# A change to a kernel

A Trainium2 kernel in Tile for eight cores. Each change is traced through the code before it is run; then its result is given, and at the end why.

## The reference

~~~python
import numpy as np
import jax
import jax.numpy as jnp
def _softmax(x, axis=-1):
    return jax.nn.softmax(x, axis=axis)
def _gelu(x):
    return jax.nn.gelu(x, approximate=True)
def _silu(x):
    return jax.nn.silu(x)
def _sigmoid(x):
    return jax.nn.sigmoid(x)
def _layernorm(x, axis=-1, eps=1e-05):
    m = jnp.mean(x, axis=axis, keepdims=True)
    v = jnp.var(x, axis=axis, keepdims=True)
    return (x - m) / jnp.sqrt(v + eps)
def _scatter_add(tgt, idx, src, axis=0):
    return tgt.at[idx].add(src)
def _segment_sum(src, seg, n):
    return jax.ops.segment_sum(src, seg, n)
kernel_name = 'mk_prb_d1_jaxref_r4_e6b66f'
def setup_float32(seed: int=0):
    np.random.seed(seed)
    _w = jnp.asarray
    def _L0_attn_setup():
        import jax, jax.numpy as jnp
        import numpy as np
        N_HEAD = 16
        R = 8
        THRESHOLD = 0.1
        def _causal_attention(Q, K, V):
            D = Q.shape[-1]
            scores = jnp.einsum('bhqd,bhkd->bhqk', Q, K) / jnp.sqrt(jnp.asarray(D, Q.dtype))
            T = Q.shape[2]
            causal = jnp.tril(jnp.ones((T, T), dtype=bool))
            scores = jnp.where(causal, scores, jnp.asarray(-jnp.inf, scores.dtype))
            probs = jax.nn.softmax(scores, axis=-1)
            return jnp.einsum('bhqk,bhkd->bhqd', probs, V)
        key = jax.random.key(0)
        k1, k2, k3 = jax.random.split(key, 3)
        B, T, C = (2, 512, 512)
        fused_dim = 3 * C
        x = jax.random.normal(k1, (B, T, C), dtype=jnp.float32)
        W_attn = jax.random.normal(k2, (fused_dim, C), dtype=jnp.float32) * (1.0 / np.sqrt(C))
        W_proj = jax.random.normal(k3, (C, C), dtype=jnp.float32) * (1.0 / np.sqrt(C))
        w_std = jnp.ones((N_HEAD,), dtype=jnp.float32) * 0.5
        w_rec = jnp.ones((N_HEAD,), dtype=jnp.float32) * 0.3
        return {'x': x, 'W_attn': W_attn, 'W_proj': W_proj, 'w_std': w_std, 'w_rec': w_rec}
    _L0_attn_in = _L0_attn_setup()
    def _L0_ffn_setup():
        import jax, jax.numpy as jnp
        import numpy as np
        B, S, H, I = (1, 64, 512, 1536)
        def _quantized_matmul(x, w, scale):
            wq = w.astype(jnp.float8_e4m3fn).astype(x.dtype)
            y = jnp.einsum('bsi,io->bso', x, wq)
            return y * scale
        key = jax.random.key(0)
        ks = jax.random.split(key, 7)
        return {'x': jax.random.normal(ks[0], (B, S, H), dtype=jnp.float32), 'gate_w': jax.random.normal(ks[1], (H, I), dtype=jnp.float32) * 0.02, 'up_w': jax.random.normal(ks[2], (H, I), dtype=jnp.float32) * 0.02, 'down_w': jax.random.normal(ks[3], (I, H), dtype=jnp.float32) * 0.02, 'gate_scale': jax.random.uniform(ks[4], (I,), dtype=jnp.float32, minval=0.5, maxval=1.5), 'up_scale': jax.random.uniform(ks[5], (I,), dtype=jnp.float32, minval=0.5, maxval=1.5), 'down_scale': jax.random.uniform(ks[6], (H,), dtype=jnp.float32, minval=0.5, maxval=1.5)}
    _L0_ffn_in = _L0_ffn_setup()
    _d = {'L0_attn_x': _L0_attn_in['x'], 'L0_attn_W_attn': _L0_attn_in['W_attn'], 'L0_attn_W_proj': _L0_attn_in['W_proj'], 'L0_attn_w_std': _L0_attn_in['w_std'], 'L0_attn_w_rec': _L0_attn_in['w_rec'], 'L0_ffn_gate_w': _L0_ffn_in['gate_w'], 'L0_ffn_up_w': _L0_ffn_in['up_w'], 'L0_ffn_down_w': _L0_ffn_in['down_w'], 'L0_ffn_gate_scale': _L0_ffn_in['gate_scale'], 'L0_ffn_up_scale': _L0_ffn_in['up_scale'], 'L0_ffn_down_scale': _L0_ffn_in['down_scale']}
    _x0 = _d['L0_attn_x']
    _d['L0_attn_x'] = jax.random.normal(jax.random.fold_in(jax.random.key(0), 1), (1, 4096, 512), dtype=_x0.dtype)
    del _x0
    return _d
def reference_float32(L0_attn_x, L0_attn_W_attn, L0_attn_W_proj, L0_attn_w_std, L0_attn_w_rec, L0_ffn_gate_w, L0_ffn_up_w, L0_ffn_down_w, L0_ffn_gate_scale, L0_ffn_up_scale, L0_ffn_down_scale):
    def _L0_attn_ref(x, W_attn, W_proj, w_std, w_rec):
        import jax, jax.numpy as jnp
        import numpy as np
        N_HEAD = 16
        R = 8
        THRESHOLD = 0.1
        def _causal_attention(Q, K, V):
            D = Q.shape[-1]
            scores = jnp.einsum('bhqd,bhkd->bhqk', Q, K) / jnp.sqrt(jnp.asarray(D, Q.dtype))
            T = Q.shape[2]
            causal = jnp.tril(jnp.ones((T, T), dtype=bool))
            scores = jnp.where(causal, scores, jnp.asarray(-jnp.inf, scores.dtype))
            probs = jax.nn.softmax(scores, axis=-1)
            return jnp.einsum('bhqk,bhkd->bhqd', probs, V)
        B, T, C = x.shape
        H = N_HEAD
        head_dim = C // H
        D_std = head_dim - R
        q_std_end = H * D_std
        k_std_end = q_std_end + H * D_std
        v_end = k_std_end + C
        q_low_end = v_end + H * R
        fused = jnp.einsum('btc,fc->btf', x, W_attn)
        def split_heads(a, d):
            return a.reshape(B, T, H, d).transpose(0, 2, 1, 3)
        Q_std = split_heads(fused[..., :q_std_end], D_std)
        K_std = split_heads(fused[..., q_std_end:k_std_end], D_std)
        V = split_heads(fused[..., k_std_end:v_end], head_dim)
        Q_low = split_heads(fused[..., v_end:q_low_end], R)
        K_low = split_heads(fused[..., q_low_end:], R)
        use_ra = (w_rec > THRESHOLD).reshape(1, H, 1, 1)
        ws = jnp.sqrt(jnp.clip(w_std, 1e-08, None)).reshape(1, H, 1, 1)
        wr = jnp.sqrt(jnp.clip(w_rec, 1e-08, None)).reshape(1, H, 1, 1)
        Qf_low = jnp.where(use_ra, wr * K_low, ws * Q_low)
        Kf_low = jnp.where(use_ra, wr * Q_low, ws * K_low)
        Qf = jnp.concatenate([ws * Q_std, Qf_low], axis=-1)
        Kf = jnp.concatenate([ws * K_std, Kf_low], axis=-1)
        out = _causal_attention(Qf, Kf, V)
        out = out.transpose(0, 2, 1, 3).reshape(B, T, C)
        return jnp.einsum('btc,oc->bto', out, W_proj)
    def _L0_ffn_ref(x, gate_w, up_w, down_w, gate_scale, up_scale, down_scale):
        import jax, jax.numpy as jnp
        import numpy as np
        B, S, H, I = (1, 64, 512, 1536)
        def _quantized_matmul(x, w, scale):
            wq = w.astype(jnp.float8_e4m3fn).astype(x.dtype)
            y = jnp.einsum('bsi,io->bso', x, wq)
            return y * scale
        gate = jax.nn.silu(_quantized_matmul(x, gate_w, gate_scale))
        up = _quantized_matmul(x, up_w, up_scale)
        fuse = gate * up
        return _quantized_matmul(fuse, down_w, down_scale)
    x = L0_attn_x
    xn = _layernorm(x, axis=-1)
    x = x + _L0_attn_ref(xn, L0_attn_W_attn, L0_attn_W_proj, L0_attn_w_std, L0_attn_w_rec) + _L0_ffn_ref(xn, L0_ffn_gate_w, L0_ffn_up_w, L0_ffn_down_w, L0_ffn_gate_scale, L0_ffn_up_scale, L0_ffn_down_scale)
    return x
_drawn_inputs = setup_float32
def setup_float32(seed=0):
    import zlib
    import numpy as np
    out = dict(_drawn_inputs(seed))
    spreads = {'L0_attn_w_std': (0.5, 0.2), 'L0_attn_w_rec': (0.30000001192092896, 0.6)}
    factors = {}
    for name, (base, spread) in spreads.items():
        noise = np.random.default_rng([zlib.crc32(name.encode()), seed]).standard_normal(out[name].shape)
        drawn = base * np.exp(spread * noise) if base else spread * noise
        out[name] = jnp.asarray(drawn.astype(out[name].dtype))
    for name, factor in factors.items():
        out[name] = (out[name] * factor).astype(out[name].dtype)
    return out
def setup_inputs():
    return {k: jnp.asarray(v).astype(jnp.bfloat16) for k, v in setup_float32(0).items()}
def reference(**inputs):
    out = reference_float32(**{k: v.astype(jnp.float32) for k, v in inputs.items()})
    return jax.tree.map(lambda v: v.astype(jnp.bfloat16), out)
~~~

## The kernel

This version passes the check below.

~~~python
import concourse.tile as tile
import concourse.bass as bass
from concourse import mybir
from concourse.masks import make_identity
from concourse.kernels.custom_comms.mesh import tile_mesh_allgather_device, tile_mesh_alltoall_device
FP = mybir.dt.float32
BF = mybir.dt.bfloat16
U16 = mybir.dt.uint16
U32 = mybir.dt.uint32
BUD = 1.0
ALU = mybir.AluOpType
AF = mybir.ActivationFunctionType
RG = [list(range(8))]
def input_shard_spec():
    ax = ("core_a", "core_b", "hbm")
    return {
        "L0_attn_w_std": (ax,),
        "L0_attn_w_rec": (ax,),
        "L0_ffn_gate_w": (("core_a", "core_b"), "hbm"),
        "L0_ffn_up_w": (("core_a", "core_b"), "hbm"),
        "L0_ffn_down_w": (("core_a", "core_b"), "hbm"),
    }
def kernel(tc, ins, outs):
    nc = tc.nc
    P = 128
    F = 256
    x2 = ins["L0_attn_x"][0]
    Wa = ins["L0_attn_W_attn"]
    Wp = ins["L0_attn_W_proj"]
    out2 = outs[0][0]
    pid = nc.partition_id()
    NCH, NS = 8, 4
    SC = 1.0 / (32.0 ** 0.5)
    ET = mybir.EngineType
    xrv = x2.rearrange("(s r p) c -> p s r c", p=P, r=8)
    with tc.sbuf_pool(name="const", bufs=1) as cp, \
         tc.sbuf_pool(name="work", bufs=3) as wp, \
         tc.sbuf_pool(name="pp", bufs=7) as ppool, \
         tc.psum_pool(name="psc", bufs=3) as psc, \
         tc.psum_pool(name="pso", bufs=1) as pso, \
         tc.psum_pool(name="psm", bufs=1) as psm, \
         tc.manual_schedule(engines={ET.PE, ET.Activation, ET.DVE, ET.Pool, ET.SP}):
        ident = cp.tile([P, P], BF, name="ident")
        make_identity(nc, ident[:])
        xres = cp.tile([P, NS, 512], BF, name="xres")
        def load_own(s):
            nc.sync.dma_start(out=xres[:, s, :], in_=xrv[:, s, bass.ds(pid, 1), :].rearrange("p o c -> p (o c)"))
        wraw = cp.tile([P, 512], BF, name="wraw")
        wsw = cp.tile([P, 512], BF, name="wsw")
        wvraw = cp.tile([64, 512], BF, name="wvraw")
        wsb = cp.tile([P, 2, 2], BF, name="wsb")
        wsr = cp.tile([P, 2], FP, name="wsr")
        hm = cp.tile([P, 2], FP, name="hm")
        load_own(0)
        nc.scalar.dma_start(out=wraw[0:48, :], in_=Wa[bass.ds(pid * 48, 48), :])
        nc.scalar.dma_start(out=wraw[48:96, :], in_=Wa[bass.ds(pid * 48 + 384, 48), :])
        nc.scalar.dma_start(out=wsb[:, 0, :], in_=ins["L0_attn_w_std"][:].partition_broadcast(P))
        nc.scalar.dma_start(out=wsb[:, 1, :], in_=ins["L0_attn_w_rec"][:].partition_broadcast(P))
        nc.gpsimd.dma_start(out=wraw[96:112, :], in_=Wa[bass.ds(pid * 16 + 1280, 16), :])
        nc.gpsimd.dma_start(out=wraw[112:128, :], in_=Wa[bass.ds(pid * 16 + 1408, 16), :])
        nc.gpsimd.dma_start(out=wsw[112:128, :], in_=Wa[bass.ds(pid * 16 + 1280, 16), :])
        nc.gpsimd.dma_start(out=wsw[96:112, :], in_=Wa[bass.ds(pid * 16 + 1408, 16), :])
        nc.gpsimd.dma_start(out=wvraw[:, :], in_=Wa[bass.ds(pid * 64 + 768, 64), :])
        nc.gpsimd.memset(hm[:, 1:2], 0.0)
        for i, lo in enumerate((24, 48, 72, 96, 104, 112, 120)):
            nc.gpsimd.affine_select(out=hm[:, 1:2], in_=hm[:, 1:2], pattern=[[0, 1]], compare_op=ALU.is_gt, fill=float(1 - i % 2), base=lo, channel_multiplier=-1)
        nc.gpsimd.tensor_scalar(hm[:, 0:1], hm[:, 1:2], -1.0, 1.0, op0=ALU.mult, op1=ALU.add)
        for s in range(1, NS):
            load_own(s)
        fraw = cp.tile([P, 3, 768], BF, name="fraw")
        nc.sync.dma_start(out=fraw[:, 0, :], in_=ins["L0_ffn_gate_w"][:])
        nc.sync.dma_start(out=fraw[:, 1, :], in_=ins["L0_ffn_up_w"][:])
        nc.sync.dma_start(out=fraw[:, 2, :].rearrange("p (k i) -> p k i", k=3), in_=ins["L0_ffn_down_w"][:].rearrange("(k p) i -> p k i", p=P))
        mask = cp.tile([P, P], BF, name="mask")
        nc.gpsimd.memset(mask[:], 1.0)
        nc.gpsimd.affine_select(out=mask[:], in_=mask[:], pattern=[[1, P]], compare_op=ALU.is_ge, fill=0.0, base=0, channel_multiplier=-1)
        shiftt = cp.tile([P, 1], FP, name="shiftt")
        nc.gpsimd.memset(shiftt[:], -60.0)
        wpr = cp.tile([P, 4, 512], BF, name="wpr")
        nc.sync.dma_start(out=wpr[:], in_=Wp[:].rearrange("(k p) c -> p k c", p=P))
        gsr = cp.tile([P, 2, 12], BF, name="gsr")
        nc.sync.dma_start(out=gsr[:, 0, :], in_=ins["L0_ffn_gate_scale"][:].rearrange("(b p) -> p b", p=P))
        nc.sync.dma_start(out=gsr[:, 1, :], in_=ins["L0_ffn_up_scale"][:].rearrange("(b p) -> p b", p=P))
        dsb = cp.tile([P, 512], BF, name="dsb")
        nc.sync.dma_start(out=dsb[:], in_=ins["L0_ffn_down_scale"][:].partition_broadcast(P))
        def mslot():
            return psm.tile([P, 512], FP, name="m", tag="m")[:]
        def mslot_bf(n):
            return mslot().bitcast(BF).rearrange("p (k t) -> p k t", k=4)[:, :, 0:n]
        def rsqrt(y, v, n):
            t = wp.tile([P, 8], FP, name="nt")[:, 0:n]
            nc.vector.tensor_scalar(t.bitcast(U32), v.bitcast(U32), 1, None, op0=ALU.logical_shift_right)
            nc.vector.tensor_scalar(y.bitcast(U32), t.bitcast(U32), -1, 0x5f3759df, op0=ALU.mult, op1=ALU.add)
            for _ in range(2):
                nc.vector.tensor_tensor(t, y, y, op=ALU.mult)
                nc.vector.scalar_tensor_tensor(t, t, -0.5, v, op0=ALU.mult, op1=ALU.mult)
                nc.vector.scalar_tensor_tensor(y, t, 1.5, y, op0=ALU.add, op1=ALU.mult)
        own = cp.tile([P, NS, 4, P], BF, name="own")
        xA = cp.tile([P, 8, 512], BF, name="xA")
        xB = cp.tile([P, 8, 3 * 512], BF, name="xB")
        def xcols(j, k):
            s, r0 = j // 2, 4 * (j % 2)
            if s == 0:
                return xA[:, r0:r0 + 4, k * P:(k + 1) * P]
            o = (s - 1) * 512 + k * P
            return xB[:, r0:r0 + 4, o:o + P]
        QT = [cp.tile([P, 512], BF, name=f"QT{j}") for j in range(NCH)]
        KT = [cp.tile([P, 256], BF, name=f"KT{j}") for j in range(NCH)]
        Vx = [cp.tile([P, 4, 2, 33], BF, name=f"Vx{j}") for j in range(NCH)]
        for j in range(NCH):
            nc.gpsimd.memset(Vx[j][:, :, :, 32:33], 1.0)
        aall = [cp.tile([P, 8, 64], BF, name=f"aall{s}") for s in range(NS)]
        wT = cp.tile([P, 4, 2, 2, 32], BF, name="wT")
        wvT = cp.tile([P, 4, 64], BF, name="wvT")
        wpT = cp.tile([P, 4, 512], BF, name="wpT")
        def ln_own(ss, extra=False):
            m = len(ss)
            stats = wp.tile([P, 4, 6], FP, name="stats")
            mv = wp.tile([P, 4, 2], FP, name="mv")
            var = wp.tile([P, 4], FP, name="var")
            rstd = wp.tile([P, 4], FP, name="rstd")
            nmr = wp.tile([P, 4], FP, name="nmr")
            n = m + 2 if extra else m
            for i, s in enumerate(ss):
                nc.vector.bn_stats(out=stats[:, i, :], in_=xres[:, s, :])
            for i, s in enumerate(ss):
                nc.vector.bn_aggr(out=mv[:, i, :], in_=stats[:, i, :])
            if extra:
                nc.vector.tensor_scalar(wsr[:], wsb[:, :, 0], hm[:, 0:1], None, op0=ALU.mult)
                nc.vector.scalar_tensor_tensor(wsr[:], wsb[:, :, 1], hm[:, 1:2], wsr[:], op0=ALU.mult, op1=ALU.add)
            nc.vector.tensor_scalar(var[:, 0:m], mv[:, 0:m, 1], 1e-5, None, op0=ALU.add)
            if extra:
                nc.vector.tensor_scalar(var[:, m:n], wsr[:], 1e-8, None, op0=ALU.max)
            rsqrt(rstd[:, 0:n], var[:, 0:n], n)
            nc.vector.scalar_tensor_tensor(nmr[:, 0:m], mv[:, 0:m, 0], -1.0, rstd[:, 0:m], op0=ALU.mult, op1=ALU.mult)
            xns = []
            for i, s in enumerate(ss):
                xn = wp.tile([P, 512], BF, name="xn", bufs=4)
                nc.vector.tensor_scalar(xn[:], xres[:, s, :], rstd[:, i:i + 1], nmr[:, i:i + 1], op0=ALU.mult, op1=ALU.add)
                xns.append(xn)
            if extra:
                scale_w(var[:, m:n], rstd[:, m:n])
            for i, s in enumerate(ss):
                pt = mslot_bf(P) if i % 2 == 0 else ring()[0].bitcast(BF).rearrange("p (k t) -> p k t", k=4)[:, :, 0:P]
                for k in range(4):
                    nc.tensor.transpose(pt[:, k, :], xns[i][:, k * P:(k + 1) * P], ident[:])
                if s == 0:
                    nc.vector.tensor_copy(own[:, s], pt)
                else:
                    nc.scalar.copy(own[:, s], pt)
        rowc = cp.tile([P, 2], FP, name="rowc")
        def scale_w(var, rstd):
            um = cp.tile([P, 2], FP, name="um")
            nc.vector.tensor_tensor(rowc[:], var, rstd, op=ALU.mult)
            nc.vector.tensor_scalar(um[96:128, 0:1], wsr[96:128, 1:2], 0.1, None, op0=ALU.is_le)
            nc.vector.tensor_scalar(um[96:128, 1:2], wsr[96:128, 1:2], 0.1, None, op0=ALU.is_gt)
            nc.vector.tensor_tensor(rowc[96:128, :], rowc[96:128, :], um[96:128, :], op=ALU.mult)
            nc.vector.tensor_scalar(wraw[:], wraw[:], rowc[:, 0:1], None, op0=ALU.mult)
            nc.vector.scalar_tensor_tensor(wraw[96:128, :], wsw[96:128, :], rowc[96:128, 1:2], wraw[96:128, :], op0=ALU.mult, op1=ALU.add)
        def ring(n=1):
            t = psc.tile([P, 2, 512], FP, name="ps")
            return t[:, 0, :], t[:, 1, :]
        def prep_w():
            b0, b1 = ring()
            ptw = b0.bitcast(BF).rearrange("p (k t) -> p k t", k=4)[:, :, 0:P]
            ptv = b1.bitcast(BF).rearrange("p (k t) -> p k t", k=4)[:, :, 0:64]
            for k in range(4):
                nc.tensor.transpose(ptv[:, k, :], wvraw[:, k * P:(k + 1) * P], ident[0:64, 0:64])
            for k in range(4):
                nc.tensor.transpose(ptw[:, k, :], wraw[:, k * P:(k + 1) * P], ident[:])
            wTv = wT[:].rearrange("p k q h d -> p k (q h) d")
            nc.scalar.copy(wTv[:, :, :, 0:24], ptw[:, :, 0:96].rearrange("p k (q d) -> p k q d", q=4))
            nc.scalar.copy(wTv[:, :, :, 24:32], ptw[:, :, 96:128].rearrange("p k (q d) -> p k q d", q=4))
            nc.scalar.copy(wvT[:], ptv)
        EARLY = 3
        def prep_chunk(j):
            early = j < EARLY
            if early:
                pq, pvb = ring()
            else:
                pq = mslot()
            for k in range(4):
                nc.tensor.matmul(pq.rearrange("p (r t) -> p r t", r=4), lhsT=wT[:, k].rearrange("p a b c -> p (a b c)"), rhs=xcols(j, k), start=(k == 0), stop=(k == 3))
            nc.vector.tensor_copy(QT[j][0:64, :], pq[0:64, :])
            pk = pq[64:128, :].rearrange("p (a b t) -> p a b t", a=2, b=2)
            for par in range(2):
                nc.vector.tensor_copy(KT[j][64 * par:64 * par + 64, :].rearrange("p (a t) -> p a t", a=2), pk[:, :, par, :])
            if early:
                nc.vector.tensor_copy(QT[j][64:128, :], QT[j][0:64, :])
            else:
                nc.gpsimd.tensor_copy(QT[j][64:128, :], QT[j][0:64, :])
            yield 1.05
            pv = (pvb if early else mslot())[:, 0:F].rearrange("p (i d) -> p i d", i=4)
            for i in range(4):
                for k in range(4):
                    nc.tensor.matmul(pv[:, i, :], lhsT=xcols(j, k)[:, i, :], rhs=wvT[:, k, :], start=(k == 0), stop=(k == 3))
            nc.vector.tensor_copy(Vx[j][:, :, :, 0:32], pv.rearrange("p i (h d) -> p i h d", h=2))
            yield 0.55
        fe = wp.tile([P, 3 * 768], BF, name="fe", tag="yall", bufs=1)
        fall_ = cp.tile([P, 8, 3 * 768], BF, name="fall")
        fall = fall_[:]
        def quant():
            fr = fraw[:].rearrange("p a b -> p (a b)")
            nc.vector.tensor_scalar(fe[:].bitcast(U16), fr.bitcast(U16), 0x7F80, None, op0=ALU.bitwise_and)
            nc.vector.tensor_scalar(fe[:], fe[:], 2.0 ** -6, 24.0, op0=ALU.max, op1=ALU.mult)
            nc.vector.tensor_tensor(fr, fr, fe[:], op=ALU.add)
            nc.vector.tensor_tensor(fr, fr, fe[:], op=ALU.subtract)
            return fr
        base = [cp.tile([P, 512], FP, name=f"base{s}") for s in range(NS)]
        hT = cp.tile([P, 12, 512], BF, name="hT")
        def ffn():
            gsf = cp.tile([P, 12], FP, name="gsf")
            usf = cp.tile([P, 12], FP, name="usf")
            nc.vector.tensor_copy(gsf[:], gsr[:, 0, :])
            nc.vector.tensor_scalar(usf[:], gsr[:, 1, :], 0.5, None, op0=ALU.mult)
            def wblk(which, k, b):
                a = which * 768 + (b % 6) * P
                return fall[:, 2 * k + b // 6, a:a + P]
            def up(g, w):
                for b in range(2 * g, 2 * g + 2):
                    pu = mslot()
                    for k in range(4):
                        nc.tensor.matmul(pu.rearrange("p (s t) -> p s t", s=4), lhsT=wblk(1, k, b), rhs=own[:, :, k, :], start=(k == 0), stop=(k == 3))
                    nc.vector.scalar_tensor_tensor(hT[:, b, :], pu, usf[:, b:b + 1], w[:, b % 2, :], op0=ALU.mult, op1=ALU.mult)
                    yield 1.05
            prev = None
            for g in range(6):
                gb = wp.tile([P, 2, 512], BF, name="gb", bufs=2)
                th = wp.tile([P, 2, 512], BF, name="th", bufs=2)
                for b in range(2 * g, 2 * g + 2):
                    pg = mslot()
                    for k in range(4):
                        nc.tensor.matmul(pg.rearrange("p (s t) -> p s t", s=4), lhsT=wblk(0, k, b), rhs=own[:, :, k, :], start=(k == 0), stop=(k == 3))
                    nc.vector.tensor_scalar(gb[:, b % 2, :], pg, gsf[:, b:b + 1], None, op0=ALU.mult)
                    yield 1.05
                nc.scalar.activation(th[:], gb[:], AF.Tanh, scale=0.5)
                nc.gpsimd.tensor_scalar(th[:], th[:], 1.0, None, op0=ALU.add)
                nc.gpsimd.tensor_tensor(th[:], th[:], gb[:], op=ALU.mult)
                if prev is not None:
                    yield from up(*prev)
                prev = (g, th)
            yield from up(*prev)
            for s in range(NS):
                pd = mslot()
                for b in range(12):
                    nc.tensor.matmul(pd.rearrange("p (r f) -> p r f", r=2), lhsT=hT[:, b, s * P:(s + 1) * P], rhs=fall[:, 2 * (b // 3):2 * (b // 3) + 2, 1536 + (b % 3) * F:1536 + (b % 3) * F + F], start=(b == 0), stop=(b == 11))
                    if b % 4 == 3 and b < 11:
                        yield 1.05
                nc.vector.tensor_tensor(base[s][:], pd, dsb[:], op=ALU.mult)
                nc.gpsimd.tensor_tensor(base[s][:], base[s][:], xres[:, s, :], op=ALU.add)
                yield 1.05
        def prep_proj():
            for o in range(2):
                pt = mslot_bf(256)
                for o2 in range(2):
                    for k in range(4):
                        nc.tensor.transpose(pt[:, k, o2 * P:(o2 + 1) * P], wpr[:, 2 * o + o2, k * P:(k + 1) * P], ident[:])
                nc.vector.tensor_copy(wpT[:, :, o * F:(o + 1) * F], pt)
                yield 0.55
        ars = {}
        def exchange(s):
            ars[s] = cp.tile([P, 8, 64], BF, name=f"ar{s}")
            tile_mesh_alltoall_device(tc, ars[s][:], aall[s][:], replica_groups=RG)
        def finish(s):
            arf = ars[s][:].rearrange("p r f -> p (r f)")
            pt = mslot_bf(P)
            for k in range(4):
                nc.tensor.transpose(pt[:, k, :], arf[:, k * P:(k + 1) * P], ident[:])
            aT = wp.tile([P, 4, P], BF, name="aT", bufs=2)
            nc.vector.tensor_copy(aT[:], pt)
            yield 0.3
            y = wp.tile([P, 512], BF, name="y", bufs=2)
            pj = mslot()
            for k in range(4):
                nc.tensor.matmul(pj, lhsT=aT[:, k, :], rhs=wpT[:, k, :], start=(k == 0), stop=(k == 3))
            nc.vector.tensor_tensor(y[:], pj, base[s][:], op=ALU.add)
            yield 1.05
            yall = wp.tile([P, 8, 512], BF, name="yall", tag="yall", bufs=1)
            tile_mesh_allgather_device(tc, yall[:], y[:], "R p f -> S p R f", replica_groups=RG)
            nc.sync.dma_start(out=out2[1024 * s:1024 * (s + 1), :].rearrange("(r p) c -> p r c", p=P), in_=yall[:])
        bursts = [(j, m) for j in range(NCH) for m in range(2 * j + 2)]
        pss, pts, pos = {}, {}, {}
        def geom(j, kt):
            off = max(kt - 4 * j, 0) * P
            return off, 512 - off
        def scores(b):
            j, m = b
            pss[b] = [psc.tile([P, 2, 512], FP, name="ps") for _ in range(2)]
            for par in range(2):
                kt = 2 * m + par
                off, n = geom(j, kt)
                jj = kt // 4
                c = ((kt % 4) // 2) * P
                for h in range(2):
                    r = 64 * par + 32 * h
                    nc.tensor.matmul(pss[b][par][:, h, 0:n], lhsT=KT[jj][r:r + 32, c:c + P], rhs=QT[j][r:r + 32, off:512], start=True, stop=True)
        def exps(b):
            j, m = b
            pts[b] = []
            for par in range(2):
                kt = 2 * m + par
                off, n = geom(j, kt)
                p = ppool.tile([P, 2, 512], BF, name="pt")
                nc.scalar.activation(p[:, :, 0:n], pss[b][par][:, :, 0:n], AF.Exp, scale=SC, bias=shiftt[:])
                if kt >= 4 * j:
                    nc.vector.tensor_tensor(p[:, :, 0:P], p[:, :, 0:P], mask[:].rearrange("p (o f) -> p o f", o=1).broadcast_to([P, 2, P]), op=ALU.mult)
                pts[b].append(p)
        def av(b):
            j, m = b
            if m == 0:
                pos[j] = pso.tile([P, 4, 2, 33], FP, name="po")
            po = pos[j]
            for par in range(2):
                kt = 2 * m + par
                off, n = geom(j, kt)
                for qb in range(off // P, 4):
                    for h in range(2):
                        nc.tensor.matmul(po[:, qb, h, :], lhsT=pts[b][par][:, h, qb * P - off:(qb + 1) * P - off], rhs=Vx[kt // 4][:, kt % 4, h, :], start=(kt == 0 and qb == 0 and h == 0), stop=(kt == 4 * j + qb), skip_group_check=True)
            if m == 2 * j + 1:
                rl = wp.tile([P, 4, 2, 1], FP, name="rl")
                nc.vector.reciprocal(rl[:], po[:, :, :, 32:33])
                nc.vector.tensor_tensor(aall[j // 2][:, 4 * (j % 2):4 * (j % 2) + 4, :].rearrange("p q (h d) -> p q h d", h=2), po[:, :, :, 0:32], rl[:].broadcast_to([P, 4, 2, 32]), op=ALU.mult)
        from collections import deque
        queue = deque()
        done = set()
        def run(budget=None, until=None):
            t = 0.0
            while queue:
                if until is not None and until in done:
                    return
                if budget is not None and t >= budget:
                    return
                name, g = queue[0]
                try:
                    t += next(g)
                except StopIteration:
                    done.add(name)
                    queue.popleft()
        def add(name, g):
            queue.append((name, g))
        lnq = {}
        with tc.collective(replica_groups=RG, shared_outs=[xA[:], xB[:], fall], sems=3) as cc:
            ln_own([0], extra=True)
            inc = cc.remote_dma_broadcast_einops(xA[:], own[:, 0].rearrange("p k t -> p (k t)"), remote_sem=cc.sems[0], repeat="R p f -> S p R f")
            cc.wait_inc(cc.sems[0], inc, acquire=[xA[:]])
            ln_own([1, 2, 3])
            prep_w()
            inc = cc.remote_dma_broadcast_einops(xB[:], own[:, 1:4].rearrange("p s k t -> p (s k t)"), remote_sem=cc.sems[1], repeat="R p f -> S p R f")
            cc.wait_inc(cc.sems[1], inc, acquire=[xB[:]])
            fr = quant()
            inc = cc.remote_dma_broadcast_einops(fall, fr, remote_sem=cc.sems[2], repeat="R p f -> S p R f")
            cc.wait_inc(cc.sems[2], inc, acquire=[fall])
        for j in range(NCH):
            add(("prep", j), prep_chunk(j))
            if j == 3:
                add("proj", prep_proj())
        add("ffn", ffn())
        run(until=("prep", 0))
        scores(bursts[0])
        prevb = None
        nb = len(bursts)
        for i, b in enumerate(bursts):
            exps(b)
            if i + 1 < nb:
                nj = bursts[i + 1][0]
                if nj != b[0]:
                    run(until=("prep", nj))
                scores(bursts[i + 1])
            if prevb is not None:
                av(prevb)
            prevb = b
            run(budget=BUD)
        av(prevb)
        run()
        for s in range(NS):
            exchange(s)
            add(("fin", s), finish(s))
        run()
~~~

## The check

Each version is built for the chip and then run in the instruction-level simulator with its race detector on. The run must end, and the outputs must be finite and agree with the reference within bounds. A version can fail by a data race, a semaphore race, a deadlock, NaN or inf, wrong values, a read of memory that it has not written, or a refusal by the build. The simulator fills memory that was never written with NaN and refuses most reads of bytes that still belong to an earlier tile. Tile gives a tile its slot at its first write; tiles of one tag take their slots in the order in which the code first writes them, while other ready work may be reordered; a deadlock over slots is found when the kernel is built. The race detector takes semaphore waits and drains, with what follows from them, as order. Queue order serves between TensorE's matmuls and transposes, except in the row-tile case below; on another engine it does not order a compute instruction's write after an earlier compute instruction's read, whatever the distance. It also counts as data races, when nothing orders them, two engines on one PSUM bank and 32-partition quadrant, reads included; two matmuls from different row tiles of one tiling mode into one bank and quadrant; and two Pool instructions in which different Q7 cores both read or both write the same 16 partitions, the cores being counted from each operand's start partition. A wait on an engine's compute instruction covers its earlier compute instructions. Most reads of SBUF or PSUM bytes last written under another tensor's name are refused, padding included.

## Change 1, to the kernel above

~~~diff
--- before.py
+++ after.py
@@ -185,10 +185,7 @@
             pk = pq[64:128, :].rearrange("p (a b t) -> p a b t", a=2, b=2)
             for par in range(2):
                 nc.vector.tensor_copy(KT[j][64 * par:64 * par + 64, :].rearrange("p (a t) -> p a t", a=2), pk[:, :, par, :])
-            if early:
-                nc.vector.tensor_copy(QT[j][64:128, :], QT[j][0:64, :])
-            else:
-                nc.gpsimd.tensor_copy(QT[j][64:128, :], QT[j][0:64, :])
+            nc.vector.tensor_copy(QT[j][64:128, :], QT[j][0:64, :])
             yield 1.05
             pv = (pvb if early else mslot())[:, 0:F].rearrange("p (i d) -> p i d", i=4)
             for i in range(4):
@@ -234,8 +231,7 @@
                     nc.vector.tensor_scalar(gb[:, b % 2, :], pg, gsf[:, b:b + 1], None, op0=ALU.mult)
                     yield 1.05
                 nc.scalar.activation(th[:], gb[:], AF.Tanh, scale=0.5)
-                nc.gpsimd.tensor_scalar(th[:], th[:], 1.0, None, op0=ALU.add)
-                nc.gpsimd.tensor_tensor(th[:], th[:], gb[:], op=ALU.mult)
+                nc.vector.scalar_tensor_tensor(th[:], th[:], 1.0, gb[:], op0=ALU.add, op1=ALU.mult)
                 if prev is not None:
                     yield from up(*prev)
                 prev = (g, th)
@@ -247,7 +243,7 @@
                     if b % 4 == 3 and b < 11:
                         yield 1.05
                 nc.vector.tensor_tensor(base[s][:], pd, dsb[:], op=ALU.mult)
-                nc.gpsimd.tensor_tensor(base[s][:], base[s][:], xres[:, s, :], op=ALU.add)
+                nc.vector.tensor_tensor(base[s][:], base[s][:], xres[:, s, :], op=ALU.add)
                 yield 1.05
         def prep_proj():
             for o in range(2):
@@ -278,6 +274,33 @@
             yall = wp.tile([P, 8, 512], BF, name="yall", tag="yall", bufs=1)
             tile_mesh_allgather_device(tc, yall[:], y[:], "R p f -> S p R f", replica_groups=RG)
             nc.sync.dma_start(out=out2[1024 * s:1024 * (s + 1), :].rearrange("(r p) c -> p r c", p=P), in_=yall[:])
+        def gather_base():
+            dst = fall.rearrange("p r f -> p r f")[:, :, 0:1024]
+            tile_mesh_allgather_device(tc, dst, base[3][:].bitcast(BF), "R p f -> S p R f", replica_groups=RG)
+        ocs = {}
+        def gather_o(j):
+            ocs[j] = cp.tile([P, 8, 256], BF, name=f"oc{j}")
+            src = aall[3][:, 4 * (j % 2):4 * (j % 2) + 4, :].rearrange("p q d -> p (q d)")
+            tile_mesh_allgather_device(tc, ocs[j][:], src, "R p f -> S p R f", replica_groups=RG)
+        def project(j):
+            oc = ocs[j][:].rearrange("p r (q d) -> p q r d", q=4)
+            yo = wp.tile([P, 4, 512], BF, name="yo", bufs=1)
+            for i in range(4):
+                og = wp.tile([P, 512], BF, name="og", bufs=2)
+                nc.vector.tensor_copy(og[:].rearrange("p (r d) -> p r d", r=8), oc[:, i])
+                pt = mslot_bf(P)
+                for k in range(4):
+                    nc.tensor.transpose(pt[:, k, :], og[:, k * P:(k + 1) * P], ident[:])
+                aT = wp.tile([P, 4, P], BF, name="aT", bufs=2)
+                nc.vector.tensor_copy(aT[:], pt)
+                yield 0.3
+                pj = mslot()
+                for k in range(4):
+                    nc.tensor.matmul(pj, lhsT=aT[:, k, :], rhs=wpT[:, k, :], start=(k == 0), stop=(k == 3))
+                r = 4 * (j % 2) + i
+                nc.vector.tensor_tensor(yo[:, i, :], pj, fall[:, r, 0:1024].bitcast(FP), op=ALU.add)
+                nc.sync.dma_start(out=out2[512 * j + P * i:512 * j + P * (i + 1), :], in_=yo[:, i, :])
+                yield 1.05
         bursts = [(j, m) for j in range(NCH) for m in range(2 * j + 2)]
         pss, pts, pos = {}, {}, {}
         def geom(j, kt):
@@ -359,6 +382,21 @@
         scores(bursts[0])
         prevb = None
         nb = len(bursts)
+        def after(b):
+            j, m = b
+            if m != 2 * j + 1:
+                return
+            if j in (1, 3, 5):
+                exchange(j // 2)
+                add(("fin", j // 2), finish(j // 2))
+                if j == 5:
+                    def gb():
+                        gather_base()
+                        yield 0.0
+                    add("gb", gb())
+            elif j >= 6:
+                gather_o(j)
+                add(("proj", j), project(j))
         for i, b in enumerate(bursts):
             exps(b)
             if i + 1 < nb:
@@ -368,11 +406,9 @@
                 scores(bursts[i + 1])
             if prevb is not None:
                 av(prevb)
+                after(prevb)
             prevb = b
             run(budget=BUD)
         av(prevb)
+        after(prevb)
         run()
-        for s in range(NS):
-            exchange(s)
-            add(("fin", s), finish(s))
-        run()
~~~

### Trace

1. The hunks in order.
 - `prep_chunk`: the copy `QT[j][0:64]` to `[64:128]` is always on VectorE.
 - `ffn`: two Pool operations on `th` become one VectorE `scalar_tensor_tensor`.
 - `ffn`: the `base[s] += xres` add moves from Pool to VectorE.
 - New `gather_base` (writes `fall[:, :, 0:1024]`), `gather_o` (new `oc6`, `oc7`) and `project` (new tags `yo`, `og`; uses `aT`, the `m` bank, `wpT`, `out2`).
 - New `after(b)`: exchanges and finishes for s = 0, 1, 2 inside the burst loop, gathers for j = 6, 7.
 - Calls to `after`; the tail loop over four exchanges goes.

2. VectorE moves. For `th`, inputs `th` and `gb` both start at partition 0, as do `base[s]` and `xres`. Algebra: (th + 1.0) * gb, the same as the removed pair with one rounding fewer. In-place outputs cover exactly their inputs. The removed Pool instructions carried only waits that Tile generates; the new ones get theirs from the same access tracking. These are legal.

3. Queue order. Is every producer emitted before its reader? `add` fills prep 0 to 3, "proj", prep 4 to 7, "ffn" before the loop. `after` at the last burst of j = 1 appends ("fin", 0), behind ffn. Then ("fin", 1), ("fin", 2), "gb", ("proj", 6), ("proj", 7). `run` works only on `queue[0]`, so generators never interleave. `finish(0)` therefore follows the writes of `base[0]` and `wpT`; "gb" follows the last `base[3]` add; `project(6)` follows "gb". The key "proj" differs from ("proj", 6), and `until` asks only for prep keys. The inner `def gb()` is local to `after` and does not touch the `gb` tile of `ffn`. The order holds.

4. Trigger timing. `after(prevb)` follows `av(prevb)`; for b = (1, 3), `m == 2*j + 1`, so `av` has already emitted the write to `aall[0][:, 4:8, :]`, and (0, 1) wrote `[:, 0:4, :]`. For j = 5, (5, 11) completes `aall[2]`. For j = 6, (6, 13) writes `aall[3][:, 0:4]`; for j = 7, (7, 15) is the last burst and is served by the `av(prevb)`, `after(prevb)` after the loop, with `run()` behind it. Every s is served once.

5. Does `gather_o(6)` read bytes that j = 7 writes? Its source is `4*(6%2) = 0` to 4, elements 0 to 255 of the row; j = 7 writes 256 to 511. They are disjoint. `"p q d -> p (q d)"` merges a contiguous [4, 64] into 256, matching `oc` rows of 256.

6. Values for j = 6. `oc[:, i]` after `"p r (q d) -> p q r d"` is [P, 8, 64]: for token block i, rank r's 64 features. `og` viewed `(r d)` has feature 64r + d, the order that the old `ars` [P, 8, 64] had. The first trip i = 0 goes to rows 3072 to 3199 with `r = 0`; i = 3 to 3456 with r = 3. For j = 7, i = 0: row 3584, r = 4; i = 3: row 3968, r = 7. `xrv` gives rank r at s = 3 the rows 3072 + 128r: 3584 for r = 4 and 3968 for r = 7. So base from rank r matches its rows. Together with fins 0 to 2 (rows 0 to 3071) all 4096 rows are written.

7. The base bytes. `base[3]` is 512 fp32, that is 1024 BF elements, equal to the destination width. `fall[:, r, 0:1024].bitcast(FP)` starts at 4608r bytes, a multiple of 4, and yields 512 fp32. Writer and reader use the one tensor `fall`; the region was also written earlier by the weight gather.

8. Can the gather overwrite weights in use? Columns 0 to 767 are gate and 768 to 1535 up; down starts at 1536 and is untouched. Local gate and up reads all precede "gb" in the queue. On a peer that lags, its matmuls might still read `fall`. The destination is then subject to the same peer-readiness as `yall`, whose slot was previously `fe` or was being read by the output DMA; the helper's body is not printed. Within a core, Tile sees PE reads of `fall` ahead of the collective's write, and readiness must wait for that. What remains is whether the helper takes a strided destination (1024 of a 2304 pitch). The `"S p R f"` destination has R as its own dimension, which expresses a pitch; printed lines show no refusal.

9. Deadlock. All cores emit the same order: exchange 0, 1, 2, then gathers. Could a collective wait on a later instruction of a peer? An exchange needs only `aall[s]`, emitted before it. Each `yall` (bufs=1) needs the preceding `yall`'s output DMA, emitted earlier on SP. `yo` (bufs=1) of j = 7 waits for four DMAs of j = 6, all emitted earlier. `og` and `aT` with two slots are consumed by transposes and matmuls emitted before the next write. PE may wait on a collective, and the collective only on earlier PE work. No back edge.

10. PSUM. psc 3 × 2 banks, pso 1, psm 1: eight, as before. In `project`, `pt` is copied before `pj` is taken, on the one `m` slot; `pj` is read before the next trip's `pt`. Its group is a plain start-to-stop chain of four matmuls. The `pso` bank is separate, so the mid-loop transposes do not clear its bits.

11. Space. Const about 149 KB including `oc` at 4096 × 2 less one `ar` of 1024; work about 32 KB with `yo` 4096 and `og` 2048; pp 14336. Around 196,000 bytes against about 212,992 usable under the Trainium skill's SBUF page. The margin exceeds 5 KiB.

12. New operands. `yo[:, i, :]` adds one PSUM input and one SBUF input, legal on VectorE; its output DMA moves bf16 to bf16 on SP, so no cast. Different `i` use disjoint bytes of `yo`.

13. Weighing. No certain fault was found. The riskiest access is the gather into `fall[:, :, 0:1024]` over weights that peers read; it closes on `queue[0]` ordering after `ffn` plus the destination release that Tile tracks. The residue is the unprinted helper with a strided slice and one more collective than before (nine against eight). The forecast is a pass.

Verdict before the run: it passes the check (chance of passing: 77 in 100).

### Result

The version produced NaN or inf.

~~~text
concourse.bass_interp.WorkerFailure: Worker process crashed during simulation: 2 (exit code 1), 3 (exit code 1), 5 (exit code 1), 6 (exit code 1), 7 (exit code 1), 8 (exit code 1)
Worker 2 raised bass_rust.NonfiniteError: base3_227 has 254 nan elements, 0.19378662109375%
(The other workers' errors are in this exception's `raised`, and on stderr.)
~~~

## Trying a fix

Worker 2 reports 254 nan elements in base3_227, 0.19378662109375%. That makes 131072 elements, 128 x 1024, so the fp32 tile of 128 x 512 was read as bf16. The line of the change that does so is the gather in `gather_base`, whose source is `base[3][:].bitcast(BF)`. Half of those elements are the low halves of fp32 words, arbitrary bits; about one pattern in 256 has all eight exponent bits set, and 65536 / 256 is 256, near 254. So the sum itself need not be wrong; the view is. The message names no tensor for the other workers. A repair can send the same bytes under their own dtype at both ends. `project` already reads them back as FP. Rounding `base[3]` to bf16 would also avoid the view, but costs precision and a tile.

~~~diff
--- before.py
+++ after.py
@@ -276,6 +276,6 @@
             nc.sync.dma_start(out=out2[1024 * s:1024 * (s + 1), :].rearrange("(r p) c -> p r c", p=P), in_=yall[:])
         def gather_base():
-            dst = fall.rearrange("p r f -> p r f")[:, :, 0:1024]
-            tile_mesh_allgather_device(tc, dst, base[3][:].bitcast(BF), "R p f -> S p R f", replica_groups=RG)
+            dst = fall.rearrange("p r f -> p (r f)").bitcast(FP).rearrange("p (r f) -> p r f", r=8)[:, :, 0:512]
+            tile_mesh_allgather_device(tc, dst, base[3][:], "R p f -> S p R f", replica_groups=RG)
         ocs = {}
         def gather_o(j):
~~~

Source [P, 512] and destination [P, 8, 512] are now both fp32; the rank pitch is 1152 words, the same 4608 bytes as before, so `project` finds each base where it looks. No tile, byte or collective is added. What remains is the helper with an fp32 operand, and whatever the early stop hid: the peers' readiness over `fall`, the two gathers of `aall[3]` and the final values. No printed line speaks against them, so a pass is more likely than not. Chance of passing: 77 in 100.

The patched version passed the check.

The pass confirms the cause: with fp32 at both ends the report is gone, and the helper accepts the strided fp32 destination. The patched version was not run on a chip. The patch only quiets the check: the gather moves the same bytes to the same places as before. It gives up no overlap and no part of the change, and no other printed gather needs mending.

## Why change 1 failed

The rule is inferred from the element count and from the repair: the source elements of a gather such as this one must be finite in the dtype in which it reads them. An upper half of a finite fp32 is a finite bf16; a lower half is only mantissa bits and carries no such promise.

Only the simulator's checker objects. Source and destination were both BF, so the transfer needed no cast. Before the change, `base[3]` was read only as fp32, in `ffn` and `finish`.

The trace in hindsight. Step 7 stopped short; what it states is true. It says "`base[3]` is 512 fp32, that is 1024 BF elements, equal to the destination width" and closes on width, alignment and tensor name. The printed `base = [cp.tile([P, 512], FP, ...)` beside `.bitcast(BF)` as the source of a transfer, under a check that fails on NaN, was enough to raise the question whether a BF view of fp32 bytes is as finite as the numbers it carries.

Step 13 named the right call, the gather into `fall`, but for a different fear, weights that peers still read. The patched version keeps that gather over the same bytes and passes.

Step 8's "readiness must wait for that" was asserted; no printed line shows how a peer's readiness is established. Step 13's count holds: three exchanges, three `yall` gathers, one base gather and two `gather_o` make nine.

To carry over. When a change moves data through a float view of another dtype, check whether every element is finite in that view. The low halves of ordinary fp32 values, read as bf16, include NaN patterns, about 1 in 256, although a copy without a cast keeps the bytes.
